# A change to a kernel

A Trainium2 kernel in raw Bass. Each change is traced through the code before it is run; then its result is given, and at the end why.

## The inputs

The reference program's inputs, by name, type and shape:

~~~text
x: float32 [128, 64, 128]
ctx_1024: float32 [128, 64, 128]
itok_BxS_0_4095: int32 [128, 64]
itok_BxS_0_511: int32 [128, 64]
L0_xattn_Wq: float32 [128, 128]
L0_xattn_bq: float32 [128]
L0_xattn_Wk: float32 [128, 128]
L0_xattn_bk: float32 [128]
L0_xattn_Wv: float32 [128, 128]
L0_xattn_bv: float32 [128]
L0_xattn_Wo: float32 [128, 128]
L0_xattn_bo: float32 [128]
L0_ffn_w1: float32 [512, 128]
L0_ffn_b1: float32 [512]
L0_ffn_w2: float32 [128, 512]
L0_ffn_b2: float32 [128]
L1_xattn_Wq: float32 [128, 128]
L1_xattn_bq: float32 [128]
L1_xattn_Wk: float32 [128, 128]
L1_xattn_bk: float32 [128]
L1_xattn_Wv: float32 [128, 128]
L1_xattn_bv: float32 [128]
L1_xattn_Wo: float32 [128, 128]
L1_xattn_bo: float32 [128]
L1_ffn_sim_matrix: float32 [128, 16]
L1_ffn_gates: float32 [16]
L1_ffn_q_proj: float32 [16, 128, 128]
L1_ffn_k_proj: float32 [16, 128, 128]
L1_ffn_v_proj: float32 [16, 128, 128]
L1_ffn_o_proj: float32 [16, 128, 128]
L2_xattn_Wq: float32 [128, 128]
L2_xattn_Wkv: float32 [16, 128]
L2_xattn_Wc: float32 [128, 128]
L2_ffn_attn_nw: float32 [128]
L2_ffn_attn_nb: float32 [128]
L2_ffn_wg: float32 [128, 8]
L2_ffn_inter_w: float32 [8, 128, 512]
L2_ffn_inter_b: float32 [8, 512]
L2_ffn_output_w: float32 [8, 512, 128]
L2_ffn_output_b: float32 [8, 128]
L2_ffn_res_inter_w: float32 [128, 512]
L2_ffn_res_inter_b: float32 [512]
L2_ffn_res_output_w: float32 [512, 128]
L2_ffn_res_output_b: float32 [128]
L2_ffn_res_coef: float32 [128, 2]
L3_xattn_kv_pos_ids: int32 [64]
L3_xattn_Wq: float32 [128, 128]
L3_xattn_Wkv: float32 [128, 256]
L3_xattn_Wo: float32 [128, 128]
L3_ffn_W_in: float32 [128, 512]
L3_ffn_b_in: float32 [512]
L3_ffn_W_out: float32 [512, 128]
L3_ffn_b_out: float32 [128]
~~~

## The kernel

This version passes the check below. Parts that the changes do not touch are left out, as marked.

~~~python
from contextlib import ExitStack
from collections import namedtuple
import concourse.bass as bass
import numpy as np
from concourse import mybir
ALU = mybir.AluOpType
ACT = mybir.ActivationFunctionType
AX_X = mybir.AxisListType.X
F32 = mybir.dt.float32
BF16 = mybir.dt.bfloat16
I32 = mybir.dt.int32
P = 128
D = 128
S = 64
H = 16
HD = D // H
TG = 4
GT = TG * P
SG = GT // S
# ... lines 20 to 32 left out
class Chain:
    def __init__(self, eng, sem, i=None, per=0):
        self.eng, self.sem, self.i, self.per, self.n = eng, sem, i, per, 0
# ... lines 36 to 39 left out
    def wait(self, n=None):
        n = self.n if n is None else n
        self.eng.wait_ge(self.sem, n if self.i is None else self.per * self.i + n)
    def close(self):
        assert self.i is None or self.per == self.n, f"a round has {self.n} steps, not {self.per}"
def wait(eng, sem, value):
    if not isinstance(value, int) or value > 0:
        eng.wait_ge(sem, value)
def settle(eng, k):
    eng.sem_inc(k.settled, 1)
def pipeline(eng, count, parts, unroll=2, behind=2):
    deepest = max(lag for lag, _ in parts)
    start = deepest + behind
    start += (count - start) % unroll
    def step(n, parity):
        for lag, part in parts:
            if not isinstance(n, int) or 0 <= n - lag < count:
                part(n - lag, (parity - lag) % unroll)
    for n in range(min(start, count)):
        step(n, n % unroll)
    if count > start:
        with eng.Fori(0, (count - start) // unroll) as i:
            for v in range(unroll):
                step(i * unroll + (start + v), (start + v) % unroll)
    for n in range(count, count + deepest):
        step(n, n % unroll)
# ... lines 66 to 71 left out
def sems(nc, ctx, phase, names):
    s = namedtuple("Semaphores", names)(*(nc.alloc_semaphore(f"{phase}_{n}") for n in names.split()))
    def give_back():
        nc.clear_and_free_semaphores(list(s))
        nc.all_engine_barrier()
    ctx.callback(give_back)
    return s
# ... lines 79 to 89 left out
        last = dve.tensor_scalar(h[:, j, :], k.x[:, t, :], k.mv[:, t, 0:1], k.rstd[:, bass.ds(t, 1)],
                                 ALU.subtract, ALU.mult)
# ... lines 92 to 103 left out
        last = dve.bn_aggr(k.mvn[:, u, j, :], k.bn6[:, u, j, :])
# ... lines 105 to 129 left out
        last = dve.bn_aggr(k.mvn[:, par, j, :], k.bn6[:, par, j, :])
# ... lines 131 to 149 left out
        last = pe.transpose(out[:, P * j:P * j + P], src[:, j, :], k.ident[:, :])
# ... lines 151 to 187 left out
def phase_l0_attention(nc, k):
    d = k.dram
    with ExitStack() as ctx:
        def sb(name, shape, dt=F32):
            return ctx.enter_context(nc.sbuf_tensor(f"l0a_{name}", shape, dt))
# ... lines 193 to 196 left out
        bias = sb("bias", [P, 3 * D])
# ... lines 198 to 291 left out
        def _(act):
# ... lines 293 to 295 left out
            def norm(g, m):
# ... lines 297 to 326 left out
        def _(pool):
            def copy_mv(g, m):
                pool.wait_ge(s.stats_ready, g + 1)
                settle(pool, k)
                pool.tensor_copy(k.mv[:, bass.ds(TG * g, TG), :], k.mvn[:, 0]).then_inc(s.mv_copied, 1)
# ... lines 332 to 398 left out
def phase_l0_ffn(nc, k):
    d = k.dram
    FC = F0 // P
    RING4 = 4
    with ExitStack() as ctx:
        def sb(name, shape, dt=F32):
            return ctx.enter_context(nc.sbuf_tensor(f"l0f_{name}", shape, dt))
# ... lines 406 to 427 left out
        half = sb("half", [P, TG])
# ... lines 429 to 436 left out
        def _(sp):
# ... lines 438 to 443 left out
            slots = EXPERTS * k.cap
# ... lines 445 to 523 left out
        def _(pool):
# ... lines 525 to 541 left out
            def copy_mv(g, m):
                pool.wait_ge(s.stats_ready, g + 1)
                settle(pool, k)
                pool.tensor_copy(k.mv[:, bass.ds(TG * g, TG), :], k.mvn[:, 0]).then_inc(s.mv_copied, 1)
            pipeline(pool, k.NG, [(1, add_bias), (2, rms2), (5, copy_mv)], unroll=RING4)
        @block.vector
        def _(dve):
# ... lines 549 to 606 left out
            def new_x(g, m):
                chain = Chain(dve, s.stats_chain, g, TG)
                dve.wait_ge(s.y_psum, g + 1)
# ... lines 610 to 615 left out
                last.then_inc(s.xn_ready, 1)
                dve.wait_ge(s.xn_ready, g + 1)
# ... lines 618 to 627 left out
def attention_core(nc, k, name, r, softmax_scale, wo_name, mask=None, bo=None):
    assert k.NT % TG == 0
    with ExitStack() as ctx:
        def sb(n, shape, dt=F32):
            return ctx.enter_context(nc.sbuf_tensor(f"{name}_{n}", shape, dt))
        s = sems(nc, ctx, name, "biased xn_ready stats_chain stats_ready mv_copied weights cleared q_ready v_ready score_psum max_ready "
# ... lines 634 to 639 left out
        vbd = sb("vbd", [P, 2, 2, H // 2, 32])
# ... lines 641 to 649 left out
        y_psum = ps[7].rearrange("p (t c) -> p t c", c=D)
# ... lines 651 to 655 left out
        def _(pool):
            pool.wait_ge(s.weights, 16 * 2)
            pool.memset(vbd[:, :, :, :, :].rearrange("p a b c d -> p (a b c d)"), 0.0).then_inc(s.cleared, 1)
            if mask:
                mask.prepare(pool)
            def prepare(t, j):
# ... lines 662 to 664 left out
                pool.tensor_tensor(kbd[:, par], r.kT[:, bass.ds(P * t, P)].unsqueeze(1).to_broadcast([P, H // 2, P]),
                                   k.headmask8.unsqueeze(2).to_broadcast([P, H // 2, P]), ALU.mult).then_inc(s.q_ready, 1)
                mask.make(pool, t, par, s.score_psum)
            def add_bias(t, j):
                if bo and j == TG - 1:
                    settle(pool, k)
                    x = k.x[:, bass.ds(t - TG + 1, TG), :]
                    pool.tensor_tensor(x, x, orow[:, :].unsqueeze(1).to_broadcast([P, TG, D]), ALU.add).then_inc(s.biased, TG)
            def copy_mv(t, j):
                if j == TG - 1:
                    pool.wait_ge(s.stats_ready, t + 1)
                    settle(pool, k)
                    pool.tensor_copy(k.mv[:, bass.ds(t - TG + 1, TG), :], k.mvn[:, 0]).then_inc(s.mv_copied, TG)
            pipeline(pool, k.NT, [(7, copy_mv), (2, add_bias), (0, prepare)], unroll=TG)
        @block.tensor
        def _(pe):
# ... lines 681 to 705 left out
            def weigh(t, j):
                par = j % 2
                pe.wait_ge(s.pT_ready, t + 1)
                pe.wait_ge(s.v_ready, 2 * t + 2)
# ... lines 710 to 720 left out
                last.then_inc(s.o_psum, 1)
            def project(t, j):
                pe.wait_ge(s.o_ready, t + 1)
                if j == 0:
                    wait(pe, s.xn_ready, t)
                pe.matmul(y_psum[:, j, :], oT[:, j % 2], wo[:, :], start=True, stop=True).then_inc(s.y_psum, 1)
            pipeline(pe, k.NT, [(2, score), (4, turn), (6, project), (5, weigh)], unroll=TG)
        @block.scalar
        def _(act):
            def copy_pT(t, j):
                act.wait_ge(s.pT_psum, t + 1)
                wait(act, s.o_psum, t - 1)
                act.copy(pT[:, j % 2].rearrange("p a n -> p (a n)"), k.banks[:, 4:6, :].rearrange("p a n -> p (a n)")).then_inc(s.pT_ready, 1)
            def exp(t, j):
                act.wait_ge(s.centred, t + 1)
                all_heads = prob[:, j].rearrange("p a n -> p (a n)")
                act.activation(all_heads, all_heads, ACT.Exp, scale=softmax_scale).then_inc(s.exp_ready, 1)
            act.activation(never[:, :], k.ident, ACT.Copy, scale=NEG).then_inc(s.never_ready, 1)
            act.wait_ge(s.cleared, 1)
            def copy_q(t, j):
                wait(act, s.score_psum, t - 1)
                settle(act, k)
                act.copy(qT[:, j % 2], r.qT[:, bass.ds(P * t, P)]).then_inc(s.qT_ready, 1)
                if mask:
                    mask.distance(act, t, j % 2)
            def copy_v(t, j):
                par = j % 2
                wait(act, s.o_psum, t - 1)
                settle(act, k)
                for p in range(2):
                    act.copy(vbd[64 * p:64 * p + 64, par].rearrange("p b (a e) (f n) -> p (b a) (e f) n", e=2, f=2)[:, :, 0:4:3, HD * p:HD * p + HD],
                             r.v2[64 * p:64 * p + 64, bass.ds(2 * t, 2), :].rearrange("p b (a e n) -> p (b a) e n", e=2, n=HD))\
                        .then_inc(s.v_ready, 1)
            pipeline(act, k.NT, [(0, copy_q), (4, copy_v), (4, copy_pT), (2, exp)], unroll=TG)
        @block.vector
        def _(dve):
            dve.wait_ge(s.weights, 16 * 2)
            def centre(t, j):
# ... lines 759 to 763 left out
                dve.tensor_tensor(prob[:, j], scores[par], top[:, par].unsqueeze(2).to_broadcast([P, H, S]), ALU.subtract)\
                    .then_inc(s.centred, 1)
            def normalise(t, j):
                par = j % 2
                dve.wait_ge(s.o_psum, t + 1)
                dve.reciprocal(rec[:, :], sum_psum).then_inc(s.rec_ready, 1)
                dve.wait_ge(s.rec_ready, t + 1)
                wait(dve, s.y_psum, t - 1)
                dve.tensor_tensor(oT[:, par], oT_psum, rec[:, :], ALU.mult).then_inc(s.o_ready, 1)
            def new_x(t, j):
# ... lines 774 to 778 left out
                dve.wait_ge(s.y_psum, t + 1)
                if bo:
                    dve.wait_ge(s.biased, t + 1)
                dve.tensor_tensor(x, x, y_psum, ALU.add).then_inc(s.xn_ready, TG)
                dve.wait_ge(s.xn_ready, t + 1)
                settle(dve, k)
# ... lines 785 to 792 left out
            pipeline(dve, k.NT, [(2, centre), (5, normalise), (6, new_x)], unroll=TG)
def residents(nc, k, ctx, name, segments=None):
    return Residents(
        qT=ctx.enter_context(nc.sbuf_tensor(f"{name}_qT", [P, k.NT * P], F32)),
        kT=ctx.enter_context(nc.sbuf_tensor(f"{name}_kT", [P, k.NT * P], F32)),
        v2=ctx.enter_context(nc.sbuf_tensor(f"{name}_v2", [P, 2 * k.NT, D // 2], F32)),
        segments=segments and ctx.enter_context(nc.sbuf_tensor(f"{name}_segments", [P, k.NT], F32)))
CORE_SEMS = ("weights x_read biased xn_ready stats_chain stats_ready mv_copied q_ready k_ready v_ready score_psum max_ready "
# ... lines 801 to 807 stand in the diff
        self.wo = sb("wo", [P, D])
        self.qT = sb("qT", [P, 2, GT])
        self.kbd = sb("kbd", [P, 2, 8, GT])
        self.vbd = sb("vbd", [P, 2, SG, v_pairs, 32])
        self.top = sb("top", [P, H])
        self.prob = sb("prob", [P, 2, H, S])
# ... lines 814 to 819 stand in the diff
        self.pT_banks = (ps[2], ps[3])
        self.oT_psum, self.sum_psum = ps[4][:, 0:P], ps[4][:, P:2 * P]
        self.y_psum = ps[5].rearrange("p (t c) -> p t c", c=D)
    def clear_v(self, pool, done):
        pool.memset(self.vbd[:, :, :, :, :].rearrange("p a b c d -> p (a b c d)"), 0.0).then_inc(done, 1)
    def score(self, pe, t, r, mask=None):
        s, j, u = self.s, r % TG, r // TG
        pe.wait_ge(s.q_ready, t - j + TG)
        pe.wait_ge(s.k_ready, t - j + TG)
        wait(pe, s.centred, t)
        if mask is not None:
            for a in range(2):
                rows = slice(64 * a, 64 * a + 64)
                pe.matmul(self.score_banks[a], self.k.twinb[rows, :], mask[rows].unsqueeze(1).to_broadcast([64, 8, S]),
                          start=True, stop=False, skip_group_check=True)
        else:
            settle(pe, self.k)
        for a in range(2):
            rows = slice(64 * a, 64 * a + 64)
            for b in range(2):
                keys = slice(P * j + S * b, P * j + S * b + S)
# ... lines 841 to 851 left out
    def weigh(self, pe, t, r):
        s, j, u = self.s, r % TG, r // TG
        pe.wait_ge(s.pT_ready, t + 1)
        pe.wait_ge(s.v_ready, t - j + TG)
# ... lines 856 to 860 left out
        for b in range(2):
            for a in range(4):
                for e in range(2):
                    last = pe.matmul(self.oT_psum[32 * a:32 * a + 32, S * b:S * b + S], self.vbd[:, u, 2 * j + b, (2 * a + e) % self.v_pairs, :],
                                     self.pT[:, r % 2, 2 * a + e, S * b:S * b + S], start=(e == 0), stop=(e == 1),
                                     skip_group_check=True)
        last.then_inc(s.o_psum, 1)
    def project(self, pe, t, r):
# ... lines 869 to 875 stand in the diff
        act.wait_ge(s.centred, t + 1)
        all_heads = self.prob[:, r % 2].rearrange("p a n -> p (a n)")
        act.activation(all_heads, all_heads, ACT.Exp, scale=self.scale).then_inc(s.exp_ready, 1)
    def copy_pT(self, act, t, r):
        s = self.s
        act.wait_ge(s.pT_psum, t + 1)
        wait(act, s.o_psum, t - 1)
        act.copy(self.pT[:, r % 2].rearrange("p a n -> p (a n)"), self.k.banks[:, 2:4, :].rearrange("p a n -> p (a n)"))\
            .then_inc(s.pT_ready, 1)
    def centre(self, dve, t, r):
# ... lines 886 to 890 left out
        dve.tensor_tensor(self.prob[:, r % 2], self.scores, self.top[:, :].unsqueeze(2).to_broadcast([P, H, S]),
                          ALU.subtract).then_inc(s.centred, 1)
    def normalise(self, dve, t, r):
        s = self.s
        dve.wait_ge(s.o_psum, t + 1)
        dve.reciprocal(self.rec[:, :], self.sum_psum).then_inc(s.rec_ready, 1)
        dve.wait_ge(s.rec_ready, t + 1)
        wait(dve, s.y_psum, t - 1)
        dve.tensor_tensor(self.oT[:, r % 2], self.oT_psum, self.rec[:, :], ALU.mult).then_inc(s.o_ready, 1)
    def new_x(self, dve, t, r):
        self.add_x(dve, t, r)
        self.stats_x(dve, t, r)
    def add_x(self, dve, t, r):
        k, s = self.k, self.s
        if r % TG < TG - 1:
            return
        x = k.x[:, bass.ds(t - TG + 1, TG), :]
        dve.wait_ge(s.y_psum, t + 1)
# ... lines 909 to 914 stand in the diff
            return
        tile = t - TG + 1
        chain = Chain(dve, s.stats_chain, tile, 1)
        dve.wait_ge(s.xn_ready, t + 1)
        settle(dve, k)
        for n in range(TG):
            chain.did(dve.bn_stats(k.bn6[:, 0, n, :], k.x[:, bass.ds(tile + n, 1), :]))
        chain.wait()
        wait(dve, s.mv_copied, tile)
        dve.memset(k.pad[:, :], 0.0)
        for n in range(TG):
            last = dve.bn_aggr(k.mvn[:, 0, n, :], k.bn6[:, 0, n, :])
        last.then_inc(s.stats_ready, TG)
    def add_bias(self, pool, t, r):
        k, s = self.k, self.s
        if self.bias is not None and r % TG == TG - 1:
            pool.wait_ge(s.x_read, t + 1)
            settle(pool, k)
            x = k.x[:, bass.ds(t - TG + 1, TG), :]
            pool.tensor_tensor(x, x, self.bias.unsqueeze(1).to_broadcast([P, TG, D]), ALU.add).then_inc(s.biased, TG)
    def copy_mv(self, pool, t, r):
        k, s = self.k, self.s
        if r % TG == TG - 1:
            pool.wait_ge(s.stats_ready, t + 1)
            settle(pool, k)
            pool.tensor_copy(k.mv[:, bass.ds(t - TG + 1, TG), :], k.mvn[:, 0]).then_inc(s.mv_copied, TG)
    def v_slots(self, u, p):
        half = slice(64 * p, 64 * p + 64)
        return self.vbd[half, u].rearrange("k q (a e) (f n) -> k (q a) (e f) n", e=2, f=2)[:, :, 0:4:3, HD * p:HD * p + HD]
def phase_l1_attention(nc, k):
    with ExitStack() as ctx:
        def sb(name, shape, dt=F32):
            return ctx.enter_context(nc.sbuf_tensor(f"l1a_{name}", shape, dt))
        s = sems(nc, ctx, "l1a", CORE_SEMS + "var_ready std_ready rstd_ready bk_ready cleared ctx_loaded hT_psum hT_ready q_psum k_psum v_psum row_psum row_ready")
        orow = sb("orow", [P, D])
        core = AttentionCore(nc, k, ctx, s, "l1a", float(HD) ** -0.5, orow[:, :])
# ... lines 951 to 957 left out
        hq_bank, k_bank = k.psum[6], k.psum[7]
# ... lines 959 to 961 left out
        def _(sp):
# ... lines 963 to 968 left out
            def load(g, u):
                wait(sp, s.v_psum, TG * (g - 1))
                wait(sp, s.ctx_loaded, 16 * g)
                sp.dma_start(ctxT[:, u, :], k.dram["ctxT"][:, bass.ds(g * GT, GT)]).then_inc(s.ctx_loaded, 16)
            pipeline(sp, k.NG, [(0, load)])
        @block.gpsimd
        def _(pool):
            core.clear_v(pool, s.cleared)
            pool.wait_ge(s.row_ready, 1)
            pipeline(pool, k.NT, [(8, lambda t, r: core.copy_mv(pool, t, r)), (1, lambda t, r: core.add_bias(pool, t, r))],
                     unroll=RING, behind=8)
        @block.tensor
        def _(pe):
            pe.wait_ge(s.weights, WEIGHTS)
            pe.matmul(hq_bank[:, 0:D], bv[:, 0:1].to_broadcast([P, P]), core.wo[:, :], start=True, stop=True).then_inc(s.row_psum, 1)
            pe.wait_ge(s.row_ready, 1)
            pe.wait_ge(s.cleared, 1)
            def feed(t, r):
                j, u = r % TG, r // TG
                at = t - j
                if j == 0:
                    pe.wait_ge(s.ctx_loaded, 4 * at + 16)
                    wait(pe, s.k_ready, at)
                    pe.matmul(k_bank, w[:, 1, :], ctxT[:, u, :], start=True, stop=True).then_inc(s.k_psum, TG)
                elif j == 1:
                    pe.wait_ge(s.x_read, at + TG)
                    wait(pe, s.v_ready, at)
                    four_transposes(pe, k, hq_bank, h).then_inc(s.hT_psum, TG)
                elif j == 2:
                    pe.wait_ge(s.hT_ready, at + TG)
# ... lines 999 to 1006 left out
            pipeline(pe, k.NT, [(4, lambda t, r: core.score(pe, t, r, k.causalb[:, 0:S])), (5, lambda t, r: core.turn(pe, t, r)),
                                (7, lambda t, r: core.project(pe, t, r)), (6, lambda t, r: core.weigh(pe, t, r)), (0, feed)],
                     unroll=RING, behind=8)
        @block.scalar
        def _(act):
# ... lines 1012 to 1021 left out
            def feed(t, r):
# ... lines 1023 to 1026 left out
                elif j == 1:
                    act.wait_ge(s.hT_psum, at + TG)
                    wait(act, s.q_psum, at)
                    act.copy(hT[:, :], hq_bank).then_inc(s.hT_ready, TG)
                    spread_k(t, r, range(3, 6))
                elif j == 2:
                    spread_k(t, r, range(6, 8)).then_inc(s.k_ready, TG)
                    act.wait_ge(s.q_psum, at + TG)
                    act.activation(core.qT[:, u, :], hq_bank, ACT.Identity, bias=bqk[:, 0:1]).then_inc(s.q_ready, TG)
                else:
                    act.wait_ge(s.v_psum, at + TG)
                    wait(act, s.o_psum, at - TG)
                    for p in range(2):
                        half = slice(64 * p, 64 * p + 64)
                        last = act.copy(core.v_slots(u, p), hq_bank[half, :].rearrange("k (m e n) -> k m e n", e=2, n=HD))
                    last.then_inc(s.v_ready, TG)
            pipeline(act, k.NT, [(5, lambda t, r: core.copy_pT(act, t, r)), (4, lambda t, r: core.exp(act, t, r)), (0, feed)],
                     unroll=RING, behind=8)
        @block.vector
        def _(dve):
# ... lines 1047 to 1051 left out
            def feed(t, r):
                j, u = r % TG, r // TG
                at = t - j
                if j == 0:
                    wait(dve, s.hT_psum, at)
# ... lines 1057 to 1062 left out
def first_max(dve, chain, z, count, w):
    shape = [P, z.shape[1], z.shape[2]]
    chain.wait(chain.did(dve.tensor_reduce(w.top, z, AX_X, ALU.max)))
    chain.wait(chain.did(dve.tensor_tensor(w.hot, z, w.top.unsqueeze(2).to_broadcast(shape), ALU.is_equal)))
    chain.wait(chain.did(dve.tensor_tensor(w.hot, w.hot, count.unsqueeze(1).to_broadcast(shape), ALU.mult)))
    chain.wait(chain.did(dve.tensor_reduce(w.index, w.hot, AX_X, ALU.min)))
    chain.wait(chain.did(dve.tensor_tensor(w.hot, count.unsqueeze(1).to_broadcast(shape),
                                           w.index.unsqueeze(2).to_broadcast(shape), ALU.is_equal)))
def weave(eng, count, deepest, step, unroll=2, behind=2):
# ... lines 1072 to 1083 left out
def phase_l1_ffn(nc, k):
    E = 16
    CHUNKS = 8
    EC = E // CHUNKS
    PAIRS = E // 2
# ... lines 1089 to 1091 left out
    with ExitStack() as ctx:
        def sb(name, shape, dt=F32):
            return ctx.enter_context(nc.sbuf_tensor(f"l1f_{name}", shape, dt))
        s = sems(nc, ctx, "l1f", X_SEMS + "gate_weights qk_weights weights w_chain sim_sums sim_root sigmoid norm_var norm_std h_ready hT_psum hT_ready "
# ... lines 1096 to 1135 left out
        def _(sp):
# ... lines 1137 to 1139 left out
            half = PAIRS * D
# ... lines 1141 to 1261 left out
        def _(act):
# ... lines 1263 to 1269 left out
            def norm(g):
                wait(act, s.hT_psum, g)
                for j in range(TG):
                    t = TG * g + j
                    last = act.activation(h[:, j, :], k.x[:, bass.ds(t, 1), :].rearrange("p a c -> p (a c)"), ACT.Identity,
                                          bias=lift[:, bass.ds(t, 1)], scale=k.rstd[:, bass.ds(t, 1)])
# ... lines 1276 to 1297 left out
            def exp(g):
                act.wait_ge(s.c_ready, g + 1)
                wait(act, s.pT_psum, g)
                for j in range(TG):
                    last = act.activation(prob[:, j, :], att_bank[:, P * j:P * j + P], ACT.Exp, bias=c1[:, 1, j:j + 1],
                                          scale=float(D) ** -0.5, accum_out=c1[:, 2, j:j + 1])
                last.then_inc(s.exp_ready, 1)
# ... lines 1305 to 1309 left out
            def copy_pT(g):
                act.wait_ge(s.pT_psum, g + 1)
                act.copy(pT[:, :, :].rearrange("p t n -> p (t n)"), att_bank).then_inc(s.pT_ready, 1)
# ... lines 1313 to 1316 left out
            def copy_yT(g):
                act.wait_ge(s.y_psum, E * (g + 1))
                wait(act, s.yt_psum, g)
                act.copy(yT[:, :, :].rearrange("p t n -> p (t n)"), out_bank).then_inc(s.yT_ready, 1)
# ... lines 1321 to 1351 left out
        def _(dve):
            first_top, first_index, second_top, second_index, inactive, rec = (g1[:, n, :] for n in range(6))
            shifted, first_hot, second_hot, rest, active = (gw[:, n] for n in range(5))
            wide = lambda ap: ap.unsqueeze(2).to_broadcast([P, TG, E])
# ... lines 1356 to 1362 left out
            dve.tensor_scalar(rnorm[:, :], rnorm[:, :], float(D), 1e-12, ALU.mult, ALU.add).then_inc(s.norm_var, 1)
# ... lines 1364 to 1367 left out
            dve.scalar_tensor_tensor(out=lift[:, :], in0=k.mv[:, :, 0], scalar=-1.0, in1=k.rstd[:, :], op0=ALU.mult,
                                     op1=ALU.mult).then_inc(s.rstd_ready, 1)
# ... lines 1370 to 1373 left out
            def gate(g, chain, part):
                go = lambda ins: chain.wait(chain.did(ins))
# ... lines 1376 to 1385 left out
                elif part == 3:
# ... lines 1387 to 1392 left out
                    dve.tensor_tensor(shifted, shifted, wide(first_top), ALU.subtract).then_inc(s.shift_ready, 1)
# ... lines 1394 to 1396 left out
                elif part == 5:
# ... lines 1398 to 1402 left out
                    dve.tensor_tensor(rw[:, :, 0:E], shifted, wide(rec), ALU.mult).then_inc(s.rw_ready, 1)
                    chain.close()
            def mix(chain):
# ... lines 1406 to 1408 left out
                go = lambda ins: chain.wait(chain.did(ins))
# ... lines 1410 to 1413 left out
            def own_parts(g, m, p):
                at = 2 * p % NB
                dve.wait_ge(rwb_loaded[p], 16 * (g + 1))
                if p == 0:
                    dve.wait_ge(s.hT_ready, g + 1)
                if 2 * p < NB:
                    wait(dve, s.y_psum, E * (g - 2) + E - NB + 2 * p + 2)
# ... lines 1421 to 1458 left out
            def weigh_ao(g, m, e):
# ... lines 1460 to 1463 left out
                else:
                    dve.wait_ge(s.y_psum, E * g + e - NB + 1)
                dve.tensor_tensor(feed[:, e % NB, :], aoT[:, m, :], rwb[:, m, e, :], ALU.mult).then_inc(s.ae_ready, 1)
            def centre(g):
# ... lines 1468 to 1471 left out
                dve.tensor_scalar(c1[:, 1, :], c1[:, 0, :], -float(D) ** -0.5, None, ALU.mult).then_inc(s.c_ready, 1)
# ... lines 1473 to 1476 left out
            def new_x(g, m):
                dve.wait_ge(s.yt_psum, g + 1)
                wait(dve, s.x_done, g - 1)
                dve.tensor_tensor(k.xn[:, m], k.x[:, bass.ds(TG * g, TG), :], att_bank.rearrange("p (t c) -> p t c", c=D), ALU.add)\
                    .then_inc(s.xn_ready, 1)
                dve.wait_ge(s.xn_ready, g + 1)
# ... lines 1483 to 1511 left out
                        join(n - 1)
                    if e == 10 and live(3):
                        new_x(n - 3, m(3))
                    if live(2):
                        weigh_ao(n - 2, m(2), e)
            weave(dve, k.NG, 3, step)
def phase_l2_attention(nc, k):
# ... lines 1519 to 1527 stand in the diff
        shift = sb("shift", [P, k.NT])
        h = sb("h", [P, TG, D])
        hT = sb("hT", [P, GT])
        q = sb("q", [P, 2, GT])
        kw = sb("kw", [P, TG, H, HD])
        vw = sb("vw", [P, TG, HD])
        v = sb("v", [P, 2, SG, HD])
# ... lines 1535 to 1539 left out
        q_bank, c_bank = k.psum[6], k.psum[7]
        choice = c_bank[:, 0:TG * S].rearrange("p (t n) -> p t n", n=S)
        kvw = c_bank[:, TG * S:TG * S + TG * 2 * HD].rearrange("p (t n) -> p t n", n=2 * HD)
        WEIGHTS = 16 * 3
        block = ctx.enter_context(nc.Block())
        def at_group(part):
            return lambda t, r: part(t, r // TG) if r % TG == 0 else None
        @block.sync
        def _(sp):
            for dst, name in ((wq, "L2_xattn_WqT"), (wkv, "L2_xattn_WkvT"), (core.wo, "L2_xattn_WcT")):
                sp.dma_start(dst[:, :], k.dram[name]).then_inc(s.weights, 16)
            def load(g, u):
                wait(sp, s.kvw_ready, TG * (g - 1))
                wait(sp, s.ctx_loaded, 16 * g)
                sp.dma_start(ctxT[:, u, :], k.dram["ctxT"][:, bass.ds(g * GT, GT)]).then_inc(s.ctx_loaded, 16)
            pipeline(sp, k.NG, [(0, load)])
        @block.gpsimd
        def _(pool):
            pool.memset(hot[:, :, :].rearrange("p t n -> p (t n)"), 0.0).then_inc(s.cleared, 1)
            core.clear_v(pool, s.cleared)
            def keep_q(at, u):
# ... lines 1561 to 1567 stand in the diff
            pe.wait_ge(s.cleared, 2)
            def turn(at, u):
                pe.wait_ge(s.h_ready, at + TG)
                wait(pe, s.k_ready, at - TG)
                four_transposes(pe, k, q_bank, h).then_inc(s.hT_psum, TG)
            def queries(at, u):
                pe.wait_ge(s.hT_ready, at + TG)
                pe.matmul(q_bank, wq[:, :], hT[:, :], start=True, stop=True).then_inc(s.q_psum, TG)
            def choose(at, u):
                pe.wait_ge(s.q_copied, at + TG)
                pe.wait_ge(s.ctx_loaded, 4 * at + 16)
                wait(pe, s.v_copied, at)
                for j in range(TG):
                    pe.matmul(kvw[:, j, :], ctxT[:, u, P * j:P * j + P], wkv[:, :], start=True, stop=True)
                for j in range(TG):
                    for b in range(2):
                        seq = slice(P * j + S * b, P * j + S * b + S)
# ... lines 1585 to 1590 left out
            def values(at, u):
                pe.wait_ge(s.hotT_ready, at + TG)
                for b in range(SG):
                    for p in range(2):
                        last = pe.matmul(c_bank[64 * p:64 * p + 64, HD * b:HD * b + HD], hotT[:, S * b:S * b + S], vw[:, b // 2, :],
# ... lines 1596 to 1604 left out
            pipeline(pe, k.NT, [(14, lambda t, r: core.score(pe, t, r)), (15, lambda t, r: core.turn(pe, t, r)),
                                (17, lambda t, r: core.project(pe, t, r)), (16, lambda t, r: core.weigh(pe, t, r)),
                                (3, at_group(turn)), (4, at_group(queries)), (5, at_group(choose)), (7, at_group(turn_hot)),
                                (8, at_group(values)), (9, at_group(keys))], unroll=RING, behind=8)
        @block.scalar
        def _(act):
            finish_stats_act(act, k, s)
            act.wait_ge(s.shift_ready, 1)
            def norm(at, u):
                wait(act, s.hT_psum, at)
                settle(act, k)
                for n in range(TG):
                    last = act.activation(h[:, n, :], k.x[:, bass.ds(at + n, 1), :], ACT.Identity, bias=shift[:, bass.ds(at + n, 1)],
                                          scale=k.rstd[:, bass.ds(at + n, 1)])
                last.then_inc(s.h_ready, TG)
            def copy_hT(at, u):
                act.wait_ge(s.hT_psum, at + TG)
                wait(act, s.q_psum, at)
                act.copy(hT[:, :], q_bank).then_inc(s.hT_ready, TG)
            def copy_q(at, u):
# ... lines 1625 to 1627 left out
                act.copy(q[:, u, :], q_bank).then_inc(s.q_copied, TG)
            def copy_kvw(at, u):
                act.wait_ge(s.choice_psum, at + TG)
                wait(act, s.k_psum, at)
                act.copy(vw[:, :, :], kvw[:, :, HD:2 * HD])
                act.copy(kw[:, :, :, :], kvw[:, :, 0:HD].unsqueeze(2).to_broadcast([P, TG, H, HD])).then_inc(s.kvw_ready, TG)
            def copy_hotT(at, u):
                act.wait_ge(s.hotT_psum, at + TG)
                wait(act, s.k_psum, at)
                act.copy(hotT[:, :], c_bank).then_inc(s.hotT_ready, TG)
            def spread_k(at, u, slots):
                act.wait_ge(s.k_psum, at + TG)
                wait(act, s.score_psum, at - TG)
# ... lines 1641 to 1651 stand in the diff
            dve.scalar_tensor_tensor(out=shift[:, :], in0=k.mv[:, :, 0], scalar=-1.0, in1=k.rstd[:, :], op0=ALU.mult, op1=ALU.mult)\
                .then_inc(s.shift_ready, 1)
            dve.wait_ge(s.cleared, 2)
            def choose(at, u):
                go = lambda ins: ins.then_inc(s.hot_chain, 1)
                wide = lambda ap: ap.unsqueeze(2).to_broadcast([P, TG, S])
                count = k.count128[:, S:P].unsqueeze(1).to_broadcast([P, TG, S])
                dve.wait_ge(s.kvw_ready, at + TG)
                go(dve.tensor_reduce(top[:, :], choice, AX_X, ALU.max))
                dve.wait_ge(s.hot_chain, at + 1)
# ... lines 1662 to 1667 stand in the diff
                wait(dve, s.hotT_psum, at)
                for b in range(2):
                    rows = slice(S * b, S * b + S)
                    last = dve.tensor_tensor(hot[rows, :, rows], count[rows], wide(index[:, :])[rows], ALU.is_equal)
                last.then_inc(s.hot_ready, TG)
            def store_v(at, u):
# ... lines 1674 to 1690 stand in the diff
TWO_PI_HIGH = 6.28125
TWO_PI_LOW = 2 * np.pi - 6.28125
def l3_projections(nc, k, r, kept):
    NP = k.NT + 1
    RING4 = 4
    with ExitStack() as ctx:
        def sb(name, shape, dt=F32):
            return ctx.enter_context(nc.sbuf_tensor(f"l3p_{name}", shape, dt))
        s = sems(nc, ctx, "l3p", "weights t_chain angles_ready trig_ready wide_ready wide_psum rows_ready got0 got1 got2 got3 x_ready "
                 "bn_ready stats_ready std_ready rec_ready shift_ready h_ready hT_psum hT_ready q_psum q_chain q_roped qT_psum q_stored "
                 "ctx_loaded k_psum k_chain k_stored v_psum v_stored")
# ... lines 1702 to 1710 left out
        table = sb("table", [P, 2, NP, HD])
        wide = sb("wide", [P, 2, P])
# ... lines 1713 to 1725 left out
        h_bank, qT_bank, k_bank, swapped_bank, v_bank, trig_bank = (k.psum[n] for n in (0, 1, 4, 5, 6, 7))
        block = ctx.enter_context(nc.Block())
        def each_group(eng, parts):
            pipeline(eng, k.NG, parts, unroll=RING4, behind=k.NG)
        @block.sync
        def _(sp):
            for dst, name in ((posi, "positions"), (segi, "segments"), (wk, "L3_xattn_Wk2"), (wv, "L3_xattn_Wv"), (wq, "L3_xattn_Wq2")):
                sp.dma_start(dst[:, :], k.dram[name]).then_inc(s.weights, 16)
            def load(g, m):
                wait(sp, s.v_psum, g - 1)
                wait(sp, s.ctx_loaded, 16 * g)
                sp.dma_start(ctxT[:, m % 2, :], k.dram["ctxT"][:, bass.ds(g * GT, GT)]).then_inc(s.ctx_loaded, 16)
# ... lines 1738 to 1748 left out
        def _(pe):
# ... lines 1750 to 1754 left out
            def keys(g, m):
                pe.wait_ge(s.ctx_loaded, 16 * (g + 1))
# ... lines 1757 to 1766 left out
            def turn(g, m):
                pe.wait_ge(s.h_ready, g + 1)
                wait(pe, s.hT_ready, g)
                four_transposes(pe, k, h_bank, h).then_inc(s.hT_psum, 1)
            def queries(g, m):
                pe.wait_ge(s.hT_ready, g + 1)
# ... lines 1773 to 1783 left out
        def _(act):
# ... lines 1785 to 1788 left out
            act.copy(key_trig[:, :, :].rearrange("p a n -> p (a n)"), trig_bank[:, 0:2 * P]).then_inc(s.rows_ready, 1)
            def root(g, m):
                act.wait_ge(s.stats_ready, g + 1)
                act.activation(rstd[:, m % 2, :], mv[:, m % 2, :, 1], ACT.Sqrt, bias=eps[:, 0:1]).then_inc(s.std_ready, 1)
            def norm(g, m):
                act.wait_ge(s.shift_ready, g + 1)
                wait(act, s.hT_psum, g)
# ... lines 1796 to 1798 left out
                last.then_inc(s.h_ready, 1)
            def copy_hT(g, m):
                act.wait_ge(s.hT_psum, g + 1)
                wait(act, s.q_psum, g - 1)
                act.copy(hT[:, m % 2, :], h_bank).then_inc(s.hT_ready, 1)
            def store_v(g, m):
                act.wait_ge(s.v_psum, g + 1)
                act.copy(r.v2[:, SG * g:SG * g + SG, :], v_bank.rearrange("p (q n) -> p q n", n=S)).then_inc(s.v_stored, 1)
            def store_q(g, m):
                act.wait_ge(s.qT_psum, g + 1)
                act.copy(r.qT[:, GT * g:GT * g + GT], qT_bank).then_inc(s.q_stored, 1)
            each_group(act, [(1, norm), (0, store_v), (1, copy_hT), (2, store_q), (0, root)])
        @block.vector
        def _(dve):
# ... lines 1813 to 1815 left out
            go = lambda ins: chain.wait(chain.did(ins))
# ... lines 1817 to 1841 left out
            def finish(g, m):
                dve.wait_ge(s.std_ready, g + 1)
                dve.reciprocal(rstd[:, m % 2, :], rstd[:, m % 2, :]).then_inc(s.rec_ready, 1)
                dve.wait_ge(s.rec_ready, g + 1)
                wait(dve, s.h_ready, g - 1)
                dve.scalar_tensor_tensor(out=shift[:, m % 2, :], in0=mv[:, m % 2, :, 0], scalar=-1.0, in1=rstd[:, m % 2, :],
                                         op0=ALU.mult, op1=ALU.mult).then_inc(s.shift_ready, 1)
# ... lines 1849 to 1859 left out
            def rope_k(g, m):
# ... lines 1861 to 1863 left out
                for a, (src, dst) in enumerate(((k_bank, out), (swapped_bank, k_part[:, :]))):
                    dve.tensor_tensor(dst.rearrange("p (q n) -> p q n", n=S), src.rearrange("p (q n) -> p q n", n=S),
                                      key_trig[:, a, 0:S].unsqueeze(1).to_broadcast([P, SG, S]), ALU.mult).then_inc(s.k_chain, 1)
# ... lines 1867 to 1875 left out
            def stats(g, m):
# ... lines 1877 to 1882 left out
                wait(dve, s.shift_ready, g - 1)
# ... lines 1884 to 1916 left out
def l3_network(nc, ctx):
    FC = F0 // P
    def sb(name, shape, dt=F32):
        return ctx.enter_context(nc.sbuf_tensor(f"l3f_{name}", shape, dt))
# ... lines 1921 to 1978 left out
def l3_ffn_up(nc, k, w, hidden):
    FC = F0 // P
    with ExitStack() as ctx:
        def sb(name, shape, dt=F32):
            return ctx.enter_context(nc.sbuf_tensor(f"l3u_{name}", shape, dt))
# ... lines 1984 to 2004 left out
        def _(act):
# ... lines 2006 to 2010 left out
            def gelu(g, m):
                for c in range(FC):
                    act.wait_ge(s.f_psum, FC * g + c + 1)
                    settle(act, k)
                    act.activation(hidden[:, c, bass.ds(GT * g, GT)], ps[4 + c], ACT.Gelu,
                                   bias=w.b_in[:, c:c + 1], scale=w.scale[:, 0, c:c + 1]).then_inc(s.f_ready, 1)
# ... lines 2017 to 2044 left out
def l3_ffn_down(nc, k, w, hidden):
    FC = F0 // P
    with ExitStack() as ctx:
        def sb(name, shape, dt=F32):
            return ctx.enter_context(nc.sbuf_tensor(f"l3d_{name}", shape, dt))
# ... lines 2050 to 2099 left out
EXPERTS = 8
# ... lines 2101 to 2105 left out
def phase_l2_ffn(nc, k, kept, network):
    FC = F0 // P
    with ExitStack() as ctx:
        def sb(name, shape, dt=F32):
            return ctx.enter_context(nc.sbuf_tensor(f"l2f_{name}", shape, dt))
# ... lines 2111 to 2116 left out
def l2_ffn_gate(nc, k, w):
    FC = F0 // P
    N = EXPERTS + 2
    RING4 = 4
    with ExitStack() as ctx:
        def sb(name, shape, dt=F32):
            return ctx.enter_context(nc.sbuf_tensor(f"l2g_{name}", shape, dt))
# ... lines 2124 to 2135 left out
        both = sb("both", [P, k.NT])
# ... lines 2137 to 2148 left out
        one = sb("one", [P, 6, TG])
        place = sb("place", [P, TG, EXPERTS])
# ... lines 2151 to 2166 left out
        def _(pool):
# ... lines 2168 to 2176 left out
            def copy_mv(g, m):
                pool.wait_ge(s.stats_ready, g + 1)
                settle(pool, k)
                pool.tensor_copy(k.mv[:, bass.ds(TG * g, TG), :], k.mvn[:, m % 2]).then_inc(s.mv_copied, 1)
# ... lines 2181 to 2184 left out
        def _(pe):
# ... lines 2186 to 2211 left out
            def count(g, m):
# ... lines 2213 to 2216 left out
                E = EXPERTS
# ... lines 2218 to 2228 left out
        def _(act):
# ... lines 2230 to 2237 left out
            def exp(g, m):
                act.wait_ge(s.shift_ready, g + 1)
                act.activation(gates[:, m % 2].rearrange("p a b -> p (a b)"), gates[:, m % 2].rearrange("p a b -> p (a b)"), ACT.Exp)\
                    .then_inc(s.gate_exp, 1)
# ... lines 2242 to 2249 left out
        def _(dve):
# ... lines 2251 to 2274 left out
            def norm(g, m):
# ... lines 2276 to 2286 left out
            wide = lambda ap, n: ap.unsqueeze(2).to_broadcast([P, TG, n])
            def shift(g, m):
                chain = Chain(dve, s.g_chain, g, 12)
                G = gates[:, m % 2]
# ... lines 2291 to 2299 left out
            def gate(g, m):
# ... lines 2301 to 2303 left out
                G = gates[:, m % 2]
# ... lines 2305 to 2312 left out
                z, count, chosen = G[:, :, groups[0][0]], k.count8, hot[:, m % 2, 0:TG, :]
# ... lines 2314 to 2327 left out
            def slots(g, m):
# ... lines 2329 to 2367 left out
def l2_ffn_experts(nc, k, w, network):
    FC = F0 // P
# ... lines 2370 to 2372 left out
    with ExitStack() as ctx:
        def sb(name, shape, dt=F32):
            return ctx.enter_context(nc.sbuf_tensor(f"l2e_{name}", shape, dt))
# ... lines 2376 to 2446 left out
        def _(dve):
            def bias(n, m):
# ... lines 2449 to 2454 left out
            def round_network():
                dve.wait_ge(s.network_loaded, 16 * 4)
                for n, m in enumerate((network.in_T, network.wout)):
                    whole = m[:, :, :]
                    wide = lambda ap: ap.unsqueeze(2).to_broadcast([P, FC, D])
# ... lines 2460 to 2514 left out
    at, columns = 0, {}
# ... lines 2516 to 2519 left out
def build_program(nc, dram, tokens):
    NT = tokens // P
    with ExitStack() as ctx:
        k = Core()
        k.dram, k.NT, k.NG = dram, NT, NT // TG
        k.x = ctx.enter_context(nc.sbuf_tensor("x", [P, NT, D], F32))
        k.mv = ctx.enter_context(nc.sbuf_tensor("mean_var", [P, NT, 2], F32))
        k.rstd = ctx.enter_context(nc.sbuf_tensor("rstd", [P, NT], F32))
# ... lines 2528 to 2550 left out
        k.before = constant("before")
        k.token = constant("token")
        k.count16 = constant("count16")
        k.count128 = constant("count128")
# ... lines 2555 to 2563 left out
        k.psum = [k.banks[:, b, :] for b in range(8)]
# ... lines 2565 to 2649 left out
~~~

## The check

Each version is built for the chip and then run in the instruction-level simulator with its race detector on. The run must end, and the outputs must be finite and agree with the reference within bounds. A version can fail by a data race, a semaphore race, a deadlock, NaN or inf, wrong values, a read of memory that it has not written, or a refusal by the build. The simulator fills memory that was never written with NaN and refuses most reads of bytes that still belong to an earlier tile.

## Change 1, to the kernel above

~~~diff
--- before.py
+++ after.py
@@ -801,7 +801,7 @@
              "centred exp_ready pT_psum pT_ready o_psum rec_ready o_ready y_psum ")
 RING = 2 * TG
 class AttentionCore:
-    def __init__(self, nc, k, ctx, s, name, softmax_scale, bias=None, v_pairs=H // 2):
+    def __init__(self, nc, k, ctx, s, name, softmax_scale, bias=None, v_pairs=H // 2, pool_adds=False):
         def sb(n, shape, dt=F32):
             return ctx.enter_context(nc.sbuf_tensor(f"{name}_{n}", shape, dt))
         self.k, self.s, self.scale, self.bias, self.v_pairs = k, s, softmax_scale, bias, v_pairs
@@ -814,6 +814,7 @@
         self.pT = sb("pT", [P, 2, 8, P])
         self.rec = sb("rec", [P, P])
         self.oT = sb("oT", [P, 2, P])
+        self.y_sb = [sb("y", [P, GT])] if pool_adds else []
         ps = k.psum
         self.score_banks = (ps[0], ps[1])
         self.scores = k.banks[:, 0:2, :].rearrange("p a (h n) -> p (a h) n", n=S)
@@ -869,7 +870,7 @@
         s, j = self.s, r % TG
         pe.wait_ge(s.o_ready, t + 1)
         if j == 0:
-            wait(pe, s.xn_ready, t)
+            wait(pe, s.y_copied if self.y_sb else s.xn_ready, t)
         pe.matmul(self.y_psum[:, j, :], self.oT[:, r % 2], self.wo[:, :], start=True, stop=True).then_inc(s.y_psum, 1)
     def exp(self, act, t, r):
         s = self.s
@@ -909,6 +910,19 @@
         if self.bias is not None:
             dve.wait_ge(s.biased, t + 1)
         dve.tensor_tensor(x, x, self.y_psum, ALU.add).then_inc(s.xn_ready, TG)
+    def copy_y(self, act, t, r):
+        s = self.s
+        if r % TG == TG - 1:
+            act.wait_ge(s.y_psum, t + 1)
+            wait(act, s.xn_ready, t - TG + 1)
+            act.copy(self.y_sb[0][:, :], self.k.psum[5]).then_inc(s.y_copied, TG)
+    def add_y_pool(self, pool, t, r):
+        k, s = self.k, self.s
+        if r % TG == TG - 1:
+            pool.wait_ge(s.y_copied, t + 1)
+            settle(pool, k)
+            x = k.x[:, bass.ds(t - TG + 1, TG), :]
+            pool.tensor_tensor(x, x, self.y_sb[0].rearrange("p (t c) -> p t c", c=D), ALU.add).then_inc(s.xn_ready, TG)
     def stats_x(self, dve, t, r):
         k, s = self.k, self.s
         if r % TG < TG - 1:
@@ -1519,9 +1533,9 @@
     with ExitStack() as ctx:
         def sb(name, shape, dt=F32):
             return ctx.enter_context(nc.sbuf_tensor(f"l2c_{name}", shape, dt))
-        s = sems(nc, ctx, "l2a", CORE_SEMS + "var_ready std_ready rstd_ready cleared shift_ready ctx_loaded h_ready hT_psum hT_ready "
+        s = sems(nc, ctx, "l2a", CORE_SEMS + "y_copied var_ready std_ready rstd_ready cleared shift_ready ctx_loaded h_ready hT_psum hT_ready "
                  "q_psum q_copied choice_psum hot_chain hot_ready kvw_ready hotT_psum hotT_ready k_psum v_psum v_copied")
-        core = AttentionCore(nc, k, ctx, s, "l2a", float(HD) ** -0.5, v_pairs=2)
+        core = AttentionCore(nc, k, ctx, s, "l2a", float(HD) ** -0.5, v_pairs=2, pool_adds=True)
         wq = sb("wq", [P, D])
         wkv = sb("wkv", [P, 2 * HD])
         ctxT = sb("ctxT", [P, 2, GT])
@@ -1561,7 +1575,7 @@
                 pool.wait_ge(s.q_copied, at + TG)
                 wait(pool, s.score_psum, at - TG)
                 pool.tensor_copy(core.qT[:, u, :], q[:, u, :]).then_inc(s.q_ready, TG)
-            pipeline(pool, k.NT, [(18, lambda t, r: core.copy_mv(pool, t, r)), (10, at_group(keep_q))], unroll=RING, behind=8)
+            pipeline(pool, k.NT, [(20, lambda t, r: core.copy_mv(pool, t, r)), (18, lambda t, r: core.add_y_pool(pool, t, r)), (10, at_group(keep_q))], unroll=RING, behind=8)
         @block.tensor
         def _(pe):
             pe.wait_ge(s.weights, WEIGHTS)
@@ -1641,11 +1655,19 @@
                 for n in slots:
                     last = act.activation(core.kbd[:, u, n, :], q_bank, ACT.Copy, scale=k.headmask8[:, n:n + 1])
                 return last
-            pipeline(act, k.NT, [(15, lambda t, r: core.copy_pT(act, t, r)), (14, lambda t, r: core.exp(act, t, r)),
+            def spread_v(at, u):
+                act.wait_ge(s.v_copied, at + TG)
+                wait(act, s.o_psum, at - TG)
+                for p in range(2):
+                    half = slice(64 * p, 64 * p + 64)
+                    slots = core.vbd[half, u].rearrange("k q e (f n) -> k q (e f) n", f=2)[:, :, 0:4:3, HD * p:HD * p + HD]
+                    last = act.copy(slots, v[half, u].unsqueeze(2).to_broadcast([64, SG, 2, HD]))
+                last.then_inc(s.v_ready, TG)
+            pipeline(act, k.NT, [(18, lambda t, r: core.copy_y(act, t, r)), (15, lambda t, r: core.copy_pT(act, t, r)), (14, lambda t, r: core.exp(act, t, r)),
                                  (3, at_group(copy_hT)), (4, at_group(copy_q)), (5, at_group(copy_kvw)), (7, at_group(copy_hotT)),
                                  (9, at_group(lambda at, u: spread_k(at, u, range(0, 4)))),
                                  (10, at_group(lambda at, u: spread_k(at, u, range(4, 8)).then_inc(s.k_ready, TG))),
-                                 (0, at_group(norm))], unroll=RING, behind=8)
+                                 (15, at_group(spread_v)), (0, at_group(norm))], unroll=RING, behind=8)
         @block.vector
         def _(dve):
             finish_stats_dve(dve, k, s)
@@ -1662,6 +1684,10 @@
                 go(dve.tensor_tensor(marks[:, :, :], choice, wide(top[:, :]), ALU.is_equal))
                 dve.wait_ge(s.hot_chain, at + 2)
                 go(dve.tensor_tensor(marks[:, :, :], marks[:, :, :], count, ALU.mult))
+            def place(at, u):
+                go = lambda ins: ins.then_inc(s.hot_chain, 1)
+                wide = lambda ap: ap.unsqueeze(2).to_broadcast([P, TG, S])
+                count = k.count128[:, S:P].unsqueeze(1).to_broadcast([P, TG, S])
                 dve.wait_ge(s.hot_chain, at + 3)
                 go(dve.tensor_reduce(index[:, :], marks[:, :, :], AX_X, ALU.min))
                 dve.wait_ge(s.hot_chain, at + 4)
@@ -1674,17 +1700,9 @@
                 dve.wait_ge(s.v_psum, at + TG)
                 wait(dve, s.v_ready, at - TG)
                 dve.tensor_copy(v[:, u].rearrange("p q n -> p (q n)"), c_bank[:, 0:SG * HD]).then_inc(s.v_copied, TG)
-            def spread_v(at, u):
-                dve.wait_ge(s.v_copied, at + TG)
-                wait(dve, s.o_psum, at - TG)
-                for p in range(2):
-                    half = slice(64 * p, 64 * p + 64)
-                    slots = core.vbd[half, u].rearrange("k q e (f n) -> k q (e f) n", f=2)[:, :, 0:4:3, HD * p:HD * p + HD]
-                    last = dve.tensor_copy(slots, v[half, u].unsqueeze(2).to_broadcast([64, SG, 2, HD]))
-                last.then_inc(s.v_ready, TG)
             pipeline(dve, k.NT, [(14, lambda t, r: core.centre(dve, t, r)), (16, lambda t, r: core.normalise(dve, t, r)),
-                                 (17, lambda t, r: core.add_x(dve, t, r)), (6, at_group(choose)), (8, at_group(store_v)),
-                                 (18, lambda t, r: core.stats_x(dve, t, r)), (15, at_group(spread_v))],
+                                 (7, at_group(place)), (6, at_group(choose)), (8, at_group(store_v)),
+                                 (19, lambda t, r: core.stats_x(dve, t, r))],
                      unroll=RING, behind=8)
 HALF = HD // 2
 LOOKBACK = 4
~~~

### Trace

1. The hunks in order.
 - `AttentionCore.__init__`: new flag `pool_adds`. When it is set, `y_sb` holds one SBUF tensor `[P, GT]` (2 KiB per partition). Otherwise `y_sb` is an empty list.
 - `project`: the release wait for PSUM bank 5 is `y_copied` or `xn_ready`.
 - New `copy_y` (ScalarE, bank 5 to `y_sb`, `y_copied`) and `add_y_pool` (GpSimd, `k.x += y_sb`, `xn_ready`).
 - Phase l2: semaphore `y_copied`, and `pool_adds=True`.
 - GpSimd list: `copy_mv` goes from lag 18 to 20, and `add_y_pool` enters at 18.
 - ScalarE list: `copy_y` at 18, `spread_v` at 15.
 - VectorE: `choose` splits into `choose` (6) and `place` (7). `add_x` and `spread_v` leave, and `stats_x` goes from 18 to 19.

2. Names. `CORE_SEMS` ends in `"y_psum "` with a space, so `y_copied` is a separate field. In l1 `y_sb` is `[]`, and the conditional in `project` never evaluates `s.y_copied`, which that tuple lacks. l1 keeps `xn_ready` from `add_x`. The tensor name is `l2a_y`, distinct from the printed `l2a_` names.

3. Legality of the new operands. `act.copy(self.y_sb[0][:, :], self.k.psum[5])` reads 512 fp32 values from one bank into SBUF, which ScalarE may do. GpSimd may not touch PSUM. Its new add takes `k.x` and `y_sb`, both SBUF, viewed as `[P, 4, 128]`. One spelling differs from the printed code: `self.y_sb[0].rearrange(...)` is called on the tensor itself, with no `[:, :]` first. The programming model shows `tensor.rearrange` in that form, so no refusal follows, though some uncertainty stays. The growth of 2 KiB cannot be set against a total, since the sizes are incomplete.

4. Can bank 5 be overwritten while ScalarE reads it? For a group starting at a, `copy_y` runs with t = a+3 and waits `y_psum >= a+4`, so all four projections are complete. The next `project`, t = a+4, j = 0, waits `y_copied >= a+4`. For a = 0 the wait is skipped at t = 0, and at t = 4 it needs 4, which the first copy gives. VectorE no longer reads bank 5 in l2, because `add_x` has left the list. Only TensorE and ScalarE meet there, ordered both ways.

5. Can `y_sb` be overwritten under GpSimd? `wait(act, s.xn_ready, t - TG + 1)` is a. At a = 0 nothing has used the tensor. At a = 4 it needs 4, which is the completion of the first add. At the last group, a = NT-4, it needs NT-4. GpSimd reads only after `y_copied >= a+4`. Both directions close, and the first read follows the full write of all 512 columns.

6. `k.x`. The Trainium skill, "GPSIMD Engine Reference", warns that consecutive GpSimd instructions are no barrier between cores. Here each core reads and writes its own partitions of `x` and `y_sb`, with no cross-core read. ScalarE's `norm` read the same group earlier on its own queue. `h_ready` feeds TensorE before `hT`, scores and projection, so the semaphore chain reaches `y_copied` after those reads. Later `norm` calls touch later groups. `stats_x` waits `xn_ready >= a+4` before `bn_stats`. `xn_ready` now has one incrementing engine in l2, as `add_x` is gone.

7. With `add_x` removed, is any VectorE ordering lost? `bn6` is rewritten by the next `stats_x`, four steps later, before its `mv_copied` wait. Between the two, `normalise` waits on its own `rec_ready`, whose reciprocal follows the old `bn_aggr` in a strict FIFO queue. At the tail, stats for a-4 run at step a+18 and `normalise(a+3)` runs at a+19, before stats at a+22. The ordering therefore remains there too. `mvn` is protected by `wait(dve, s.mv_copied, tile)`.

8. `spread_v` on ScalarE. It waits `v_copied >= at+4` before reading `v[:, u]`. `store_v` waits `v_ready >= at-4`, the spread of group at-8 with the same u. The write to `vbd[:, u]` waits `o_psum >= at-4`, so weighing of group at-8 is over. `weigh` waits `v_ready >= t-j+4`. ScalarE shows no wait on `cleared` before this write. However, VectorE waits `cleared >= 2` before any `store_v`, and `v_copied` carries that order on. The view is `[64, 8, 2, 8]` on both sides: stride-16 chunks 0 and 3, eight columns each. The `last` increment covers the first half by FIFO completion.

9. The split of `choose`. Per group there are four `hot_chain` increments, base at = 4g: maximum (at+1), equality (at+2), product (at+3), minimum (at+4). `choose` issues three and `place` waits at+3, then issues the fourth. Could the next `choose` come between? `place(at)` is at step at+7 and `choose(at+4)` at step at+10, so no. `marks` was read by the minimum, and `place` waits for that at at+4 before going on. `go`, `wide` and `count` are defined again in `place`. The `choice` part of bank 7 is read in `choose` before `hot_ready`, which `place` still gives.

10. Does the split deadlock? At step at+7 VectorE runs centre(at-7), normalise(at-9), then place. TensorE at that step issues score(at-7), turn(at-8), project(at-10) and weigh(at-9) before `turn_hot`, so both VectorE predecessors are served first. ScalarE's `copy_hotT` comes after the copies fed by those TensorE parts. `store_v(at)` on VectorE is at step at+8, after `values` can receive `hotT`.

11. Does the new y path deadlock? Steps for group a:
 - TensorE project(a+3) at a+20, needing normalise(a+3) from VectorE at a+19.
 - ScalarE `copy_y` at a+21, first in its step, needing the above and the earlier add, GpSimd step a+17.
 - TensorE project(a+4) at a+21, needing that copy and normalise(a+4) from VectorE at a+20. ScalarE's step a+20 needs TensorE work through a+20, such as queries for group a+16.
 - GpSimd add at a+21, VectorE stats at a+22, GpSimd `copy_mv` at a+23.
 - Stats wait `mv_copied >= a`, given at step a+19.
 Every wait points to an earlier step, or to an earlier part of the same step. `spread_v(a)` at a+15 precedes weigh(a) at a+16 and store_v(a+8) at a+16. Its own `o_psum >= a-4` is met at step a+11. No cycle is found.

12. Loop bounds. If NT is a multiple of 8, the starts are 28 to 32 for GpSimd, 26 to 32 for ScalarE and 27 to 32 for VectorE. Each start is at least its deepest lag, so no negative tile enters the dynamic loop. The tail runs to `count + deepest`, so the last add (t = NT-1, step NT+17) and `copy_mv` (step NT+19) are issued. An NT only divisible by 4 still gives a valid start from the same formula. Slot u = r // TG keeps parity because unroll is 8.

13. The riskiest new access is the bank 5 read by ScalarE against the next group's projection. It is closed by `wait(pe, s.y_copied if self.y_sb else s.xn_ready, t)`. The handoff of `k.x` closes through `xn_ready`. What remains is the bare `rearrange` and the unprinted space total, neither showing a fault. The forecast is a pass.

Verdict before the run: it passes the check (chance of passing: 88 in 100).

### Result

The version passed the check. It also gave the right result on a Trainium2 chip.

## Why change 1 passed

A near version failed with a data race:

~~~text
RaceCondition: Serialization hazard (Pool instruction with Q7 core 4 reading SBUF partitions 64-79 then Pool instruction with Q7 core 0 reading SBUF partitions 64-79): the earlier instruction is Pool instruction #159 and engine Pool is only synchronized with Pool instructions through #157 when the current instruction issues; two Q7 cores both reading, or both writing, the same 16 SBUF partitions at the same time can corrupt data and hang the Pool engine (seen on trn2 hardware). Make the Pool engine wait for the earlier instruction's completion before it issues the current one.
Earlier instruction:
[cut]
~~~

From that version to this one:

~~~diff
--- before.py
+++ after.py
@@ -1576,15 +1576,5 @@
                 wait(pool, s.score_psum, at - TG)
                 pool.tensor_copy(core.qT[:, u, :], q[:, u, :]).then_inc(s.q_ready, TG)
-            def spread_v(at, u):
-                pool.wait_ge(s.v_copied, at + TG)
-                wait(pool, s.o_psum, at - TG)
-                settle(pool, k)
-                for p in range(2):
-                    half = slice(64 * p, 64 * p + 64)
-                    slots = core.vbd[half, u].rearrange("k q e (f n) -> k q (e f) n", f=2)[:, :, 0:4:3, HD * p:HD * p + HD]
-                    last = pool.tensor_copy(slots, v[half, u].unsqueeze(2).to_broadcast([64, SG, 2, HD]))
-                last.then_inc(s.v_ready, TG)
-            pipeline(pool, k.NT, [(20, lambda t, r: core.copy_mv(pool, t, r)), (18, lambda t, r: core.add_y_pool(pool, t, r)),
-                                  (15, at_group(spread_v)), (10, at_group(keep_q))], unroll=RING, behind=8)
+            pipeline(pool, k.NT, [(20, lambda t, r: core.copy_mv(pool, t, r)), (18, lambda t, r: core.add_y_pool(pool, t, r)), (10, at_group(keep_q))], unroll=RING, behind=8)
         @block.tensor
         def _(pe):
@@ -1666,9 +1656,17 @@
                     last = act.activation(core.kbd[:, u, n, :], q_bank, ACT.Copy, scale=k.headmask8[:, n:n + 1])
                 return last
+            def spread_v(at, u):
+                act.wait_ge(s.v_copied, at + TG)
+                wait(act, s.o_psum, at - TG)
+                for p in range(2):
+                    half = slice(64 * p, 64 * p + 64)
+                    slots = core.vbd[half, u].rearrange("k q e (f n) -> k q (e f) n", f=2)[:, :, 0:4:3, HD * p:HD * p + HD]
+                    last = act.copy(slots, v[half, u].unsqueeze(2).to_broadcast([64, SG, 2, HD]))
+                last.then_inc(s.v_ready, TG)
             pipeline(act, k.NT, [(18, lambda t, r: core.copy_y(act, t, r)), (15, lambda t, r: core.copy_pT(act, t, r)), (14, lambda t, r: core.exp(act, t, r)),
                                  (3, at_group(copy_hT)), (4, at_group(copy_q)), (5, at_group(copy_kvw)), (7, at_group(copy_hotT)),
                                  (9, at_group(lambda at, u: spread_k(at, u, range(0, 4)))),
                                  (10, at_group(lambda at, u: spread_k(at, u, range(4, 8)).then_inc(s.k_ready, TG))),
-                                 (0, at_group(norm))], unroll=RING, behind=8)
+                                 (15, at_group(spread_v)), (0, at_group(norm))], unroll=RING, behind=8)
         @block.vector
         def _(dve):
~~~

The place that could most easily have broken is where `spread_v` runs. It works on two halves, `half = slice(64 * p, 64 * p + 64)`, so the operands of its second copy start at partition 64.

The near version ran it as `pool.tensor_copy(slots, ...)`. The deciding rule comes from the message: two Q7 cores must not both read, or both write, the same 16 partitions at the same time. In a Pool instruction the cores are counted from the operand's start partition, so at start 64 core 0 reads 64-79. In an instruction of 128 partitions starting at 0, core 4 reads them. Pool was synchronized only through #157 when the later read issued, and the earlier one was #159. The later is likely the p = 1 copy and the earlier a full-width instruction such as `keep_q`, which runs at step 14, just before the first `spread_v` at step 15 (`add_y_pool` first issues its add at step 21); the message does not name them. `settle(pool, k)` only increments a semaphore and waits for nothing.

Here `last = act.copy(slots, ...)` moves both halves to ScalarE. The printed Pool instructions of this phase, `clear_v`, the `hot` memset, `keep_q`, `add_y_pool` and `copy_mv`, all start at 0 over 128 partitions, so each core keeps its own 16. The move keeps its waits on `s.v_copied` and `s.o_psum`, and bank 5 is held by `wait(pe, s.y_copied if self.y_sb else s.xn_ready, t)`.

The trace in hindsight. The forecast was right. Steps 4, 5 and 8 decided it: bank 5 and `y_sb` are ordered in both directions, and `spread_v` on ScalarE keeps both of its waits. Step 6 came nearest to the near version's hazard, saying each core uses its own partitions, but tested only the new add and never named the start partition as the reason. No step asked why the half-partition copies belong off Pool. Step 10 leaned on the left-out waits of `turn_hot`. The result settles two doubts, the bare `rearrange` on `self.y_sb[0]` and the space for its 2 KiB.

To carry over. When work moves to or from the Pool engine, list the start partition of each Pool operand: a copy starting at 64 beside a full-width instruction starting at 0 puts two Q7 cores on the same partitions unless Pool waits for the earlier one's completion.
